# A change to a kernel

A Trainium2 kernel in raw Bass. Each change is traced through the code before it is run; then its result is given, and at the end why.

## The inputs

From the reference program:

~~~python
kernel_name = 'mk_prb_d1_jaxref_r8_1df775'
_drawn_inputs = setup_inputs
def setup_inputs(seed: int=0):
    np.random.seed(seed)
    _w = jnp.asarray
    def _L0_attn_setup():
        import jax, jax.numpy as jnp
        import numpy as np
        B, T, D, H = (4, 256, 128, 16)
        HD = D // H
        EPS = 1e-05
        NEG = 10000000000.0
        key = jax.random.key(seed)
        k1, k2, k3 = jax.random.split(key, 3)
        return {'target': jax.random.normal(k1, (B, T, D), dtype=jnp.float32), 'w_qkv': jax.random.normal(k2, (D, 3 * D), dtype=jnp.float32) * 0.02, 'w_proj': jax.random.normal(k3, (D, D), dtype=jnp.float32) * (0.02 / np.sqrt(24.0)), 'b_proj': jnp.zeros((D,), dtype=jnp.float32), 'ln_gamma': jnp.ones((D,), dtype=jnp.float32), 'ln_beta': jnp.zeros((D,), dtype=jnp.float32)}
    _L0_attn_in = _L0_attn_setup()
    def _L0_ffn_setup():
        import jax, jax.numpy as jnp
        import numpy as np
        E, D, MULT, K = (8, 128, 4, 2)
        B, S = (4, 256)
        H = MULT * D
        key = jax.random.key(seed)
        k0, k1, k2, k3 = jax.random.split(key, 4)
        x = jax.random.normal(k0, (B, S, D), dtype=jnp.float32)
        Wr = jax.random.normal(k1, (E, D), dtype=jnp.float32) * D ** (-0.5)
        W1 = jax.random.normal(k2, (E, D, H), dtype=jnp.float32) * D ** (-0.5)
        b1 = jnp.zeros((E, H), dtype=jnp.float32)
        W2 = jax.random.normal(k3, (E, H, D), dtype=jnp.float32) * H ** (-0.5)
        b2 = jnp.zeros((E, D), dtype=jnp.float32)
        return {'x': x, 'Wr': Wr, 'W1': W1, 'b1': b1, 'W2': W2, 'b2': b2}
    _L0_ffn_in = _L0_ffn_setup()
    _d = {'L0_attn_target': _L0_attn_in['target'], 'L0_attn_w_qkv': _L0_attn_in['w_qkv'], 'L0_attn_w_proj': _L0_attn_in['w_proj'], 'L0_attn_b_proj': _L0_attn_in['b_proj'], 'L0_attn_ln_gamma': _L0_attn_in['ln_gamma'], 'L0_attn_ln_beta': _L0_attn_in['ln_beta'], 'L0_ffn_Wr': _L0_ffn_in['Wr'], 'L0_ffn_W1': _L0_ffn_in['W1'], 'L0_ffn_b1': _L0_ffn_in['b1'], 'L0_ffn_W2': _L0_ffn_in['W2'], 'L0_ffn_b2': _L0_ffn_in['b2']}
    _x0 = _d['L0_attn_target']
    _d['L0_attn_target'] = jax.random.normal(jax.random.fold_in(jax.random.key(seed), 1), (32, 256, 128), dtype=_x0.dtype)
    del _x0
    return _d
def setup_inputs(seed=0):
    import zlib
    import numpy as np
    out = dict(_drawn_inputs(seed))
    spreads = {'L0_attn_b_proj': (0.0, 0.1),
     'L0_attn_ln_gamma': (1.0, 0.2),
     'L0_attn_ln_beta': (0.0, 0.1),
     'L0_ffn_b1': (0.0, 0.544),
     'L0_ffn_b2': (0.0, 0.371)}
    factors = {'L0_attn_w_qkv': 8.0, 'L0_attn_w_proj': 8.0}
    for name, (base, spread) in spreads.items():
        noise = np.random.default_rng([zlib.crc32(name.encode()), seed]).standard_normal(out[name].shape)
        drawn = base * np.exp(spread * noise) if base else spread * noise
        out[name] = jnp.asarray(drawn.astype(out[name].dtype))
    for name, factor in factors.items():
        out[name] = (out[name] * factor).astype(out[name].dtype)
    return out
~~~

## The kernel

This version passes the check below. Parts that the changes do not touch are left out, as marked.

~~~python
from contextlib import ExitStack
import concourse.bass as bass
from concourse import mybir
F32 = mybir.dt.float32
F16 = mybir.dt.float16
BF16 = mybir.dt.bfloat16
I32 = mybir.dt.int32
U32 = mybir.dt.uint32
ALU = mybir.AluOpType
ACT = mybir.ActivationFunctionType
AX = mybir.AxisListType
P = 128
def attention_and_moe(nc, x, w_qkv, w_proj, b_proj, gamma, beta, w_router, w1, b1, w2, b2, out):
    B, T, D = x.shape
    E, _, HID = w1.shape
    H = 16
    HD = D // H
    QT = T // P
    NT = B * QT
# ... lines 20 to 22 left out
    SHIFT_ROW = 3
    LN_EPS = 1e-5
    SCALE = 1.0 / HD ** 0.5
    SHIFT_UNIT = 64.0
# ... lines 27 to 33 stand in the diff
    assert D == P and QT == 2 and HD == 8 and G * J == H and ROWS == 4 * HD
    ctx = ExitStack()
    with ctx:
        def sb(name, shape, dt=F32):
            return ctx.enter_context(nc.sbuf_tensor(name, shape, dt))
# ... lines 39 to 45 stand in the diff
        xn_all = xn_rows[:, :, 0:D]
        xnT16 = sb("xnT16", [P, B, 2, T], F16)
        ident = sb("ident", [P, P])
        ident16 = sb("ident16", [P, P], F16)
# ... lines 50 to 53 left out
        wr = sb("wr", [E, D])
        wr16 = sb("wr16", [P, 2, E], F16)
# ... lines 56 to 94 left out
        best = sb("best", [P, 2, NT], BF16)
# ... lines 96 to 106 left out
        BITS = (E - 1).bit_length()
        UNROLL = 8
        FIELDS = UNROLL + 2
        RUNS = NS // UNROLL + 1
        assert NS % UNROLL == 0 and FIELDS * BITS < 31
        padded_experts = sb("padded_experts", [P, UNROLL * RUNS + 2])
        packed = sb("packed", [P, 2, RUNS])
        packed_i = sb("packed_i", [P, 2, RUNS], I32)
        slot = sb("slot", [P, 2, NT])
        slot_i = sb("slot_i", [P, NT, 2], U32)
        fill = sb("fill", [P, NS * S // P // 16, SW])
        past = fill[:, :, :].rearrange("p r d -> p (r d)")[:, 0:NS * E].rearrange("p (t e) -> p t e", e=E)
        w_parts = xnT16[:, :, :, :].rearrange("p b w q -> p (b w q)").rearrange("p (w x) -> p w x", w=4)
        w1_parts = w_parts[:, 0:2, :].rearrange("p w (e h) -> p w e h", e=E)
        w2_parts = w_parts[:, 2:4, :].rearrange("p w (e c d) -> p w e c d", e=E, c=HC)
        b1_all = sb("b1_all", [P, E, HC])
        b2_twice = sb("b2_twice", [2, E, D])
        b2_high, b2_parts = (split[:, 4 * u:4 * u + 4, :].rearrange("p r q -> p (r q)").rearrange("p (e d) -> p e d", e=E)
                             for u in range(2))
        minus_row = sb("minus_row", [2, 1])
        xg = fill[:, 0:8, :].rearrange("p (b t) d -> p b t d", b=4)
        xgT = xgT_raw[:, :].bitcast(F16).rearrange("p (b w s) -> p b w s", b=2, w=2)
        hT = probs[:, 0:2, :].rearrange("p b (c s) -> p b c s", s=S)
# ... lines 130 to 141 stand in the diff
        x_loaded = [sem(f"x_loaded{c}") for c in range(2 * CHUNKS)]
        weights_loaded = sem("weights_loaded")
        consts = sem("consts")
        prep = sem("prep")
# ... lines 146 to 177 left out
        res_ready = sem("res_ready")
# ... lines 179 to 187 left out
        sent = [sem(f"sent{u}") for u in range(2)]
# ... lines 189 to 196 left out
        h_parts_ready = sem("h_parts_ready")
        y_filled = sem("y_filled")
        b2_ready = sem("b2_ready")
# ... lines 200 to 209 stand in the diff
        USES = [
            ("maxA", "m0", MAXIMA), ("maxB", "m1", MAXIMA), ("misc", "qk", PROJECT),
            ("head", "o1", FINISH), ("maxA", "m2", MAXIMA), ("maxB", "m3", MAXIMA),
            ("misc", "v", MAXIMA), ("maxA", "m4", MAXIMA), ("wide0", "s0", SOFT),
            ("maxB", "m5", MAXIMA), ("wide1", "s1", SOFT), ("misc", "oT0", FINISH),
            ("maxA", "m6", MAXIMA), ("maxB", "m7", MAXIMA), ("wide0", "s2", SOFT),
            ("misc", "oT1", FINISH), ("maxA", "m8", MAXIMA), ("maxB", "m9", MAXIMA),
            ("head", "onT", FINISH), ("wide1", "s3", SOFT), ("maxA", "m10", MAXIMA),
            ("wide0", "s4", SOFT), ("maxB", "m11", MAXIMA), ("head", "o0", SOFT),
            ("misc", "shift", MAXIMA), ("wide1", "s5", SOFT), ("head", "proj", FINISH),
        ]
        LAST_AFTER, SUM_AFTER, SEND_AFTER = "shift", "s0", ("m0", "s2")
        TAIL = 24
        assert (TAIL - STAGES + 1) % 2 == 0
        SCORES = [(0, (0,)), (0, (1,)), (1, (0, 1)), (0, (2,)), (0, (3,)), (1, (2, 3))]
        def has(s, stage):
            return 0 <= s - stage < B if isinstance(s, int) else True
        def use(s, what):
            name = next(n for n, w, _ in USES if w == what)
            mine = [(w, h) for n, w, h in USES if n == name]
# ... lines 230 to 236 left out
        def room(eng, s, what):
            name, before = use(s, what)
            if not isinstance(before, int) or before > 0:
                eng.wait_ge(emptied[name], before)
            return buf(name), filled[name]
        def full(eng, s, what):
            name, before = use(s, what)
            eng.wait_ge(filled[name], before + 1)
            return buf(name), emptied[name]
        def made(eng, s, what):
            name, before = use(s, what)
            eng.wait_ge(emptied[name], before + 1)
        def later(eng, sem_, count, when):
            if when:
                eng.wait_ge(sem_, count)
        def beyond(s, n):
            return s > n if isinstance(s, int) else True
        def steps(eng, step, after=((), ()), first_tile=None, written_out=False):
            experts = None
            first_whole = STAGES - 1 if not written_out else TAIL
            count = TAIL - first_whole
            for s in range(1, first_whole):
                step(s, s % 2)
                for other in after[s] if s < len(after) else ():
                    other()
            if count:
                with eng.Fori(0, count // 2) as i:
                    for k in range(2):
                        step(i * 2 + (first_whole + k), k)
            for s in range(first_whole + count, B + STAGES - 1):
                if s == B + 2 and first_tile:
                    experts = first_tile()
                step(s, s % 2)
            return experts
        def experts_of(eng, i):
            return eng.value_load(packed_i[0:1, 0, bass.ds(i, 1)], min_val=0, max_val=(1 << FIELDS * BITS) - 1)
        def expert_of(experts, k, back):
            return (experts >> BITS * (k + 2 - back)) & (E - 1)
        def tiles(eng, step, load=True, experts=None, begun=0):
            for s in range(begun, UNROLL):
                step(s, s, experts)
            with eng.Fori(0, NS // UNROLL - 1) as i:
                experts = experts_of(eng, i + 1) if load else None
                for k in range(UNROLL):
                    step(i * UNROLL + (UNROLL + k), k, experts)
            experts = experts_of(eng, NS // UNROLL) if load else None
            step(NS, 0, experts)
            step(NS + 1, 1, experts)
        def first(s):
            return s < NS if isinstance(s, int) else True
        def hides(s):
            return 1 <= s <= NS if isinstance(s, int) else True
# ... lines 289 to 303 left out
        def second(s):
            return s >= 2 if isinstance(s, int) else True
# ... lines 306 to 320 left out
        def wait_normed(eng, g):
            if g < ACT_GROUPS:
                eng.wait_ge(normed_act, g + 1)
            else:
                eng.wait_ge(normed_dve, g - ACT_GROUPS + 1)
        block = ctx.enter_context(nc.Block())
        @block.sync
        def _(sp):
            xt = x.rearrange("b (t p) d -> p (b t) d", p=P)
            for c in range(2 * CHUNKS):
                cols = slice(c * TC // 2, (c + 1) * TC // 2)
                sp.dma_start(x_all[:, cols, :], xt[:, cols, :]).then_inc(x_loaded[c], 16)
            def load_piece(i):
                w = w1[2 * i:2 * i + 2].rearrange("e p h -> p e h") if i < PIECES // 2 else \
                    w2[2 * i - PIECES:2 * i + 2 - PIECES].rearrange("e (c p) d -> p (e c) d", p=P)
                sp.dma_start(piece[i % 2].rearrange("p (a b) -> p a b", b=w.shape[2]), w).then_inc(piece_loaded[i % 2], 16)
            def fill_slots():
                sp.wait_ge(fill_ready, 1)
                xs = x_slots.rearrange("(c p r) d -> c p (r d)", c=16, p=P)
                for c in range(16):
                    sp.dma_start(xs[c, :, :], fill[:, :, :].rearrange("p r d -> p (r d)")).then_inc(slots_filled, 16)
                with nc.allow_non_contiguous_dma(reason="biases by hidden unit, once"):
                    sp.dma_start(b1_all[:, :, :], b1.rearrange("e (c p) -> p e c", p=P)).then_inc(expert_weights, 16)
                sp.dma_start(b2_twice[:, :, :], b2.rearrange("(o e) d -> o e d", o=1).to_broadcast([2, E, D])).then_inc(expert_weights, 16)
                for i in range(2):
                    load_piece(i)
            def load_half(b, par, h):
                gs = slice(2 * h, 2 * h + 2)
                qr = qk_rows[par, 0, :, :, :].rearrange("(g j d) t q -> j (d t) g q", g=G, j=J)
                kr = qk_rows[par, 1, :, :, :].rearrange("(g jd) t q -> (jd t) g q", g=G)
                for j in range(J):
# ... lines 352 to 357 stand in the diff
                        sp.wait_ge(piece_low, i - 1)
                        load_piece(i)
                if has(s, MAXIMA):
                    b = s - MAXIMA
                    if has(s - 1, SOFT):
                        name, before = use(s - 1, "s5")
                        sp.wait_ge(filled[name], before + 1)
                    sp.wait_ge(rows_stored, b * 16 + 16)
                    sp.nop(nofuse=True)
                    load_half(b, 1 - par, 1)
                if isinstance(s, int) and s == MAXIMA:
                    fill_slots()
                if has(s, PROJECT):
                    made(sp, s, "qk")
                    sp.nop(nofuse=True)
                    sp.wait_ge(qk_high_ready, s + 1)
                    sp.nop(nofuse=True)
                    sp.dma_start(qk_rows[par, :, :, :, :].rearrange("c p t q -> p c (t q)"),
                                 split[:, :, :].rearrange("p (c t) q -> p c (t q)", c=2)).then_inc(rows_stored, 16)
                    if has(s, SOFT):
                        name, before = use(s, "s2")
                        sp.wait_ge(filled[name], before + 1)
                    sp.wait_ge(rows_stored, s * 16 + 16)
                    sp.nop(nofuse=True)
                    load_half(s, par, 0)
                if has(s, MAXIMA):
                    b = s - MAXIMA
                    made(sp, s, "shift")
                    sp.nop(nofuse=True)
# ... lines 387 to 395 stand in the diff
            sp.wait_ge(packing, EXPERTS_PACKED)
            def tile(s, k, experts):
                quad = k % 4
                if not first(s):
                    return
# ... lines 401 to 414 stand in the diff
            pool.memset(eps[:, :], LN_EPS).then_inc(consts, 1)
            pool.memset(padded_experts[:, :], 0.0).then_inc(consts, 1)
            pool.memset(split[:, :, :], 0.0).then_inc(consts, 1)
            pool.memset(ident[:, :], 0.0).then_inc(consts, 1)
            pool.memset(ident16[:, :], 0.0).then_inc(consts, 1)
            pool.memset(mask16[:, :], 0.0).then_inc(consts, 1)
            pool.memset(half[:, :], -0.5).then_inc(consts, 1)
            pool.memset(ones[:, :], 1.0).then_inc(consts, 1)
            pool.memset(ones16[:, :], 1.0).then_inc(consts, 1)
            pool.memset(one_rows[:, :], 1.0).then_inc(consts, 1)
            pool.memset(after16[:, :], 0.0).then_inc(consts, 1)
            pool.wait_ge(consts, 12)
            pool.affine_select(out=head_edge[:, :], in_=head_edge[:, :], compare_op=ALU.not_equal, fill=1.0, base=0,
                               pattern=[[-HD, H]], channel_multiplier=1).then_inc(consts, 1)
            pool.affine_select(out=ident[:, :], in_=ident[:, :], compare_op=ALU.not_equal, fill=1.0, base=0,
                               pattern=[[-1, P]], channel_multiplier=1).then_inc(consts, 1)
            pool.affine_select(out=ident16[:, :], in_=ident16[:, :], compare_op=ALU.not_equal, fill=MASKED, base=0,
                               pattern=[[-1, P]], channel_multiplier=1).then_inc(consts, 1)
            pool.affine_select(out=mask16[:, :], in_=mask16[:, :], compare_op=ALU.is_ge, fill=-MASKED, base=0,
                               pattern=[[-1, P]], channel_multiplier=1).then_inc(consts, 1)
            pool.affine_select(out=after16[:, :], in_=after16[:, :], compare_op=ALU.is_gt, fill=-1.0, base=0,
                               pattern=[[1, P]], channel_multiplier=-1).then_inc(consts, 1)
            pool.iota(order[:, :], pattern=[[-1, E]], base=E, channel_multiplier=0,
# ... lines 438 to 452 stand in the diff
                pool.wait_ge(var_ready, c + 1)
                pool.tensor_tensor(rstd[:, begin:end], var[:, begin:end], half[:, 0:end - begin], ALU.pow).then_inc(rstd_ready, 1)
                if c == 1:
                    pool.wait_ge(w_high, 1)
                    pool.tensor_tensor(w16[:, 1, :], wqkv[:, :], w16[:, 0, :], ALU.subtract).then_inc(w_low, 1)
# ... lines 458 to 464 stand in the diff
                wait_normed(pool, 2 * c + 1)
                pool.tensor_tensor(x_all[:, tiles_, :], x_all[:, tiles_, :],
                                   beta_bc[:, :].rearrange("p (o d) -> p o d", o=1).to_broadcast([P, NT // BETA_PARTS, D]), ALU.add).then_inc(offset_ready, 1)
            def send_tile(t):
                for c in range(2):
                    pool.indirect_dma_start(out=x_slots, out_offset=bass.IndirectOffsetOnAxis(ap=slot_i[:, t, c:c + 1], axis=0),
                                            in_=xn_rows[:, t, :], in_offset=None).then_inc(sent[t % 2], 16)
            def mask(s, u):
                made(pool, s, f"s{u}")
                pool.nop(nofuse=True)
                n, width = (J, T) if SCORES[u][0] == 0 else (2 * J, P)
                part = probs[:, u, :].rearrange("p (j q) -> p j q", q=width)[:, :, 0:P]
                pool.affine_select(out=part, in_=part, compare_op=ALU.is_ge, fill=0.0, base=0,
                                   pattern=[[0, n], [1, P]], channel_multiplier=-1).then_inc(probs_ready, 1)
            def sums(s):
                b = s - FINISH
                if has(s - 1, FINISH):
                    made(pool, s - 1, "proj")
                pool.tensor_tensor(xpb[:, :, :], xn_all[:, bass.ds(b * QT, QT), :],
                                   bproj_bc[:, :].rearrange("p (o d) -> p o d", o=1).to_broadcast([P, QT, D]), ALU.add).then_inc(xpb_ready, 1)
            def step(s, par):
                if isinstance(s, int) and s == SEND:
                    pool.wait_ge(slots_filled, 256)
                    pool.wait_ge(route, ROUTE_DONE)
                for _, what, stage_ in USES:
                    if what[0] == "s" and what != "shift" and has(s, SOFT):
# ... lines 491 to 493 left out
                    if what == SUM_AFTER and has(s, FINISH):
                        sums(s)
                if has(s, FINISH):
                    b = s - FINISH
# ... lines 498 to 512 stand in the diff
            act.dma_start(wp[:, :], w_proj).then_inc(weights_loaded, 16)
            act.dma_start(wr[:, :], w_router).then_inc(weights_loaded, 16)
            act.dma_start(bproj_bc[:, :], b_proj.rearrange("(o d) -> o d", o=1).to_broadcast([P, D])).then_inc(weights_loaded, 16)
            act.dma_start(gamma_bc[:, :], gamma.rearrange("(o d) -> o d", o=1).to_broadcast([P, D])).then_inc(weights_loaded, 16)
            act.dma_start(beta_bc[:, :], beta.rearrange("(o d) -> o d", o=1).to_broadcast([P, D])).then_inc(weights_loaded, 16)
# ... lines 518 to 520 left out
            act.activation(wr16[:, 0, :], bank["head"][:, 0:E], ACT.Copy, scale=ROUTER_SCALE).then_inc(wr_high, 1)
# ... lines 522 to 524 left out
            def exp_of_logits():
                act.wait_ge(less_top, 2)
                act.activation(prob[:, :, :], prob[:, :, :], ACT.Exp, scale=1.0 / ROUTER_SCALE).then_inc(exp_router, 1)
                act.activation(top[:, 1, :], top[:, 1, :], ACT.Exp, scale=1.0 / ROUTER_SCALE).then_inc(exp_router, 1)
            def copy(s, what, dst, cols, rows=P, scale=1.0):
                ps, empty = full(act, s, what)
                act.activation(dst, ps[0:rows, 0:cols], ACT.Copy, scale=scale).then_inc(empty, 1)
            def exp(s, u):
                ps, empty = full(act, s, f"s{u}")
                act.activation(probs[:, u, :], ps[:, :], ACT.Exp, scale=SCALE).then_inc(empty, 1)
            def step(s, par):
                for _, what, stage_ in USES:
# ... lines 537 to 542 left out
                    elif what == "v":
                        ps, empty = full(act, s, what)
                        act.activation(v_aug[:, 1 - par, :, :, 0:HD],
                                       ps[:, 0:QT * D].rearrange("p (t h d) -> p t h d", t=QT, h=H), ACT.Copy).then_inc(empty, 1)
# ... lines 547 to 559 left out
            def hidden(s, par, e, half_):
                act.wait_ge(h_filled, s * 2 + (half_ + 1))
                for c in range(HC // 2 * half_, HC // 2 * (half_ + 1)):
                    act.activation(hT[:, par, c, :], wide[par][:, S * c:S * (c + 1)], ACT.Gelu,
                                   bias=b1_all[:, bass.ds(e, 1), c:c + 1].rearrange("p a b -> p (a b)")).then_inc(h_ready, 1)
# ... lines 565 to 568 left out
            def tile(s, k, experts):
                quad = k % 4
                par = quad % 2
                if hides(s):
                    hidden(s - 1, 1 - par, expert_of(experts, k, 1), 0)
                if first(s):
                    act.wait_ge(xg_T_filled, s + 1)
                    act.activation(xgT[:, par, 0, :], bank[("maxA", "misc")[par]][:, 0:S], ACT.Copy).then_inc(xg_T_high, 1)
                if hides(s):
                    high_hidden(s - 1, 1 - par, 0)
                    hidden(s - 1, 1 - par, expert_of(experts, k, 1), 1)
# ... lines 580 to 591 stand in the diff
                experts = experts_of(act, 0)
                tile(0, 0, experts)
                return experts
            for g in range(GROUPS):
                if g < ACT_GROUPS:
                    if 4 * g in [begin for begin, _ in MOMENTS]:
                        act.wait_ge(moments_ready, [begin for begin, _ in MOMENTS].index(4 * g) + 1)
                    for t in range(4 * g, 4 * g + 4):
                        ins = act.activation(xn_all[:, t, :], x_all[:, t, :], ACT.Identity, bias=offset[:, t:t + 1], scale=rstd[:, t:t + 1])
                    ins.then_inc(normed_act, 1)
                if g > 0:
                    high_group(g - 1)
                if g == EARLY_AFTER:
                    step(0, 0)
# ... lines 606 to 620 stand in the diff
            def normalise_group(g):
                for t in range(4 * g, 4 * g + 4):
                    ins = V.tensor_scalar(xn_all[:, t, :], x_all[:, t, :], mean[:, t:t + 1], rstd[:, t:t + 1], ALU.subtract, ALU.mult)
                ins.then_inc(normed_dve, 1)
# ... lines 625 to 628 left out
            def low_router():
                dve.wait_ge(wr_high, 1)
                V.scalar_tensor_tensor(out=wr16[:, 1, :], in0=bank["head"][:, 0:E], scalar=ROUTER_SCALE, in1=wr16[:, 0, :],
                                       op0=ALU.mult, op1=ALU.subtract).then_inc(wr_low, 1)
            def tiles_moments(begin, end):
                for t in range(begin, end):
                    if t % 8 == 0:
                        dve.wait_ge(x_loaded[t // 8], 16)
                    V.bn_stats(stats[:, t, :], x_all[:, t, :]).then_inc(prep, 1)
            prep_count = 2
            def moments(c):
# ... lines 640 to 646 left out
                V.tensor_tensor(var[:, cols], se, so, ALU.add).then_inc(prep, 1)
                V.tensor_tensor(mean[:, cols], me, mo, ALU.add).then_inc(prep, 1)
                dve.wait_ge(prep, prep_count + 1)
                V.tensor_tensor(dev[:, cols], dev[:, cols], dev[:, cols], ALU.mult).then_inc(prep, 1)
                dve.wait_ge(prep, prep_count + 4)
                V.scalar_tensor_tensor(out=var[:, cols], in0=dev[:, cols], scalar=D / 4.0, in1=var[:, cols],
                                       op0=ALU.mult, op1=ALU.add).then_inc(prep, 1)
                dve.wait_ge(prep, prep_count + 5)
                V.scalar_tensor_tensor(out=var[:, cols], in0=var[:, cols], scalar=1.0 / D, in1=eps[:, 0:end - begin],
                                       op0=ALU.mult, op1=ALU.add).then_inc(var_ready, 1)
                prep_count += 5
            def offsets(c):
                cols = slice(*MOMENTS[c])
                dve.wait_ge(rstd_ready, c + 1)
                V.scalar_tensor_tensor(out=offset[:, cols], in0=mean[:, cols], scalar=-0.5, in1=rstd[:, cols],
                                       op0=ALU.mult, op1=ALU.mult).then_inc(moments_ready, 1)
            route_count = 0
            def then(ins):
                nonlocal route_count
                route_count += 1
                ins.then_inc(route, 1)
                dve.wait_ge(route, route_count)
# ... lines 669 to 672 left out
            def picks():
# ... lines 674 to 676 left out
                for c in range(2):
                    of = (logits, others)[c]
                    then(V.tensor_reduce(top[:, c, :], of[:, :, :], axis=AX.X, op=ALU.max))
                    then(V.tensor_tensor(is_top16[:, :, :], of[:, :, :], over_experts(top[:, c, :]), ALU.is_equal))
                    then(V.tensor_tensor(key16[:, :, :], is_top16[:, :, :], over_tiles(order16[:, :], NT), ALU.mult))
                    then(V.tensor_reduce(best[:, c, :], key16[:, :, :], axis=AX.X, op=ALU.max))
                    then(V.tensor_tensor(pick16[:, c, :, :], over_tiles(order16[:, :], NT), over_experts(best[:, c, :]), ALU.is_equal))
                    if c == 0:
                        then(V.scalar_tensor_tensor(out=others[:, :, :].rearrange("p t e -> p (t e)"),
                                                    in0=pick16[:, 0, :, :].rearrange("p t e -> p (t e)"), scalar=-FAR,
                                                    in1=wide[0][:, 0:NT * E], op0=ALU.mult, op1=ALU.add))
                assert route_count == ROUTE_PICKED + 1, route_count
            def places():
# ... lines 690 to 696 stand in the diff
                then(V.tensor_scalar(padded_i[:, :], padded[:, :], float(S - 1), None, ALU.add))
                then(V.tensor_scalar(padded_i[:, :], padded_i[:, :], S.bit_length() - 1, None, ALU.logical_shift_right))
                then(V.tensor_scalar(padded[:, :], padded_i[:, :], float(S), None, ALU.mult))
                then(V.tensor_tensor_scan(ends[:, :], ones[:, 0:E], padded[:, :], 0.0, ALU.mult, ALU.add))
                then(V.tensor_tensor(padded[:, :], ends[:, :], padded[:, :], ALU.subtract))
                for e in range(E):
                    V.tensor_tensor_scan(place[:, :, e], ones[:, :], total.rearrange("p (t e) -> p t e", e=E)[:, :, e],
                                         padded[:, e:e + 1], ALU.mult, ALU.add).then_inc(route, 1)
                    route_count += 1
                dve.wait_ge(exp_router, 2)
                then(V.tensor_reduce(red[:, :], prob[:, :, :], axis=AX.X, op=ALU.add))
                then(V.tensor_tensor(rank[:, :, :], wide[1][:, 0:512].rearrange("p (t e) -> p t e", e=E), place[:, :, :], ALU.add))
                for c in range(2):
                    V.tensor_tensor((others, place)[c][:, :, :], pick16[:, c, :, :], rank[:, :, :], ALU.mult).then_inc(route, 1)
# ... lines 711 to 714 left out
                for c in range(2):
                    V.tensor_reduce(slot[:, c, :], (others, place)[c][:, :, :], axis=AX.X, op=ALU.add).then_inc(route, 1)
# ... lines 717 to 755 left out
            def normalise(s, t):
# ... lines 757 to 759 left out
                dve.wait_ge(rden_ready, (s - FINISH) * 2 + (t + 1))
                V.tensor_tensor(o_n[:, t, :, :], heads[:, :, 0:HD],
                                rden[:, :].rearrange("p (h o) -> p h o", o=1).to_broadcast([P, H, HD]), ALU.mult).then_inc(empty, 1)
# ... lines 763 to 768 left out
            def add_and_measure(s):
# ... lines 770 to 772 left out
                V.tensor_tensor(x2[:, :, :], ps[:, 0:QT * D].rearrange("p (t d) -> p t d", t=QT), xpb[:, :, :], ALU.add).then_inc(empty, 1)
# ... lines 774 to 781 left out
                V.tensor_scalar(mv2[:, :, 1], mv2[:, :, 1], LN_EPS, None, ALU.add).then_inc(mv2_ready, 1)
            def last(s):
                b = s - LAST
                for t in range(QT):
                    V.scalar_tensor_tensor(out=y2[:, t, :], in0=x2[:, t, :], scalar=mv2[:, t, 0:1], in1=gamma_bc[:, :],
                                           op0=ALU.subtract, op1=ALU.mult).then_inc(y2_ready, 1)
                dve.wait_ge(rstd2_ready, b * 1 + 1)
                for t in range(QT):
                    dve.wait_ge(y2_ready, b * 2 + (t + 1))
                    mine = x_all[:, bass.ds(b * QT + t, 1), :].rearrange("p a d -> p (a d)")
                    V.scalar_tensor_tensor(out=mine, in0=y2[:, t, :], scalar=rstd2[:, t:t + 1], in1=mine,
                                           op0=ALU.mult, op1=ALU.add).then_inc(res_ready, 1)
            def step(s, par):
# ... lines 795 to 816 left out
            def split_b2():
                dve.wait_ge(rows_stored, 16 * B)
# ... lines 819 to 822 left out
                V.scalar_tensor_tensor(out=b2_parts[0:2, :, :], in0=b2_high[0:2, :, :], scalar=minus_row[:, :], in1=b2_twice[:, :, :],
                                       op0=ALU.mult, op1=ALU.add).then_inc(b2_ready, 1)
# ... lines 825 to 833 left out
                                ALU.subtract).then_inc(h_parts_ready, 1)
            def tile(s, k, experts):
                quad = k % 4
# ... lines 837 to 852 stand in the diff
            tiles_moments(0, 8)
            moments(0)
            tiles_moments(8, 12)
# ... lines 856 to 879 left out
            V.tensor_scalar(mean[:, cols], mean[:, cols], 0.5, None, ALU.mult).then_inc(prep, 1)
# ... lines 881 to 885 left out
            for g in range(GROUPS - ACT_GROUPS + 5, GROUPS):
                low_group(g)
            picks()
# ... lines 889 to 906 stand in the diff
                pe.wait_ge(x_low, g + 1)
                for t in range(4 * g, 4 * g + 4):
                    for n_, (xp, wp_) in enumerate(PRODUCTS):
# ... lines 910 to 920 left out
            def step(s, par):
# ... lines 922 to 1026 left out
            def all_emptied(names):
                for name in names:
                    pe.wait_ge(emptied[name], B * sum(n == name for n, _, _ in USES))
            def tile(s, k, experts):
                quad = k % 4
                par = quad % 2
                e_2, e_1 = expert_of(experts, k, 2), expert_of(experts, k, 0)
                if first(s):
                    pe.wait_ge(xg_loaded[quad], (s - quad) * 4 + 16)
                    later(pe, xg_T_ready, s - 1, beyond(s, 1))
                    for t in range(2):
                        last = nc.tensor.transpose(bank[("maxA", "misc")[par]][:, P * t:P * (t + 1)], xg[:, quad, t, 0:D], ident[:, :])
                    last.then_inc(xg_T_filled, 1)
                if second(s):
                    later(pe, y_ready, s * 2 - 6, beyond(s, 3))
                    results = bank[("head", "maxB")[par]]
                    for t in range(2):
                        M(results[:, D * t:D * (t + 1)], one_rows[:, :], b2_parts[:, bass.ds(e_2, 1), :].rearrange("p a d -> p (a d)"),
                          start=(t == 0), stop=False, skip_group_check=True)
                    for c in range(HC):
                        if c % 2 == 0:
                            pe.wait_ge(h_parts_ready, s * 2 + (c // 2 - 3))
                        for t in range(2):
                            for n_, (hp, wp_) in enumerate(PRODUCTS):
                                last = M(results[:, D * t:D * (t + 1)], hT_parts[:, par, hp, c, P * t:P * (t + 1)],
                                         w2_parts[:, wp_, bass.ds(e_2, 1), c, :].rearrange("p a d -> p (a d)"),
                                         start=False, stop=(c == HC - 1 and n_ == 2), skip_group_check=True)
                    last.then_inc(y_filled, 1)
                if first(s):
                    pe.wait_ge(xg_T_ready, s + 1)
                    for c in range(HC):
                        for n_, (wp_, xp) in enumerate(PRODUCTS):
                            last = M(wide[par][:, S * c:S * (c + 1)], w1_parts[:, wp_, bass.ds(e_1, 1), P * c:P * (c + 1)].rearrange("p a d -> p (a d)"),
                                     xgT[:, par, xp, :], start=(n_ == 0), stop=(n_ == 2))
                        if c % 2 == 1:
                            last.then_inc(h_filled, 1)
            def first_tile():
# ... lines 1064 to 1067 left out
                experts = experts_of(pe, 0)
# ... lines 1069 to 1087 left out
            experts = steps(pe, step, after=((), (count_picks,)), first_tile=first_tile)
# ... lines 1089 to 1109 left out
~~~

## The check

Each version is built for the chip and then run in the instruction-level simulator with its race detector on. The run must end, and the outputs must be finite and agree with the reference within bounds. A version can fail by a data race, a semaphore race, a deadlock, NaN or inf, wrong values, a read of memory that it has not written, or a refusal by the build. The simulator fills memory that was never written with NaN and refuses most reads of bytes that still belong to an earlier tile.

## Change 1, to the kernel above

~~~diff
--- before.py
+++ after.py
@@ -27,7 +27,7 @@
     MASKED = 32768.0
     S = 2 * P
     NS = B * T * 2 // S + E
-    SW = D + 5
+    SW = D + 4
     NOWHERE = float(1 << 29)
     CHUNKS = 4
     TC = NT // CHUNKS
@@ -39,7 +39,7 @@
         def sem(name):
             return ctx.enter_context(nc.semaphore(name))
         qk_rows = nc.dram_tensor("qk_rows", [2, 2, P, 4, T], F16).ap()
-        parts_dram = nc.dram_tensor("parts_dram", [2 * B * T + NS * S, D], F32).ap()
+        out_rows = out.rearrange("b t d -> (b t) d")
         x_slots = nc.dram_tensor("x_slots", [NS * S, SW], F32).ap()
         x_all = sb("x_all", [P, NT, D])
         xn_rows = sb("xn_rows", [P, NT, SW])
@@ -130,12 +130,8 @@
         hT_parts = probs[:, 2:4, :].bitcast(F16).rearrange("p b (w c s) -> p b w c s", w=2, s=S)
         Y_BUFS, DEST_BUFS = 4, 8
         y = o_T[:, :, :].rearrange("p b (t d) -> p b t d", d=D)
-        spare_row = sb("spare_row", [P, NS * 2])
         dest = sb("dest", [P, DEST_BUFS, 2], I32)
-        chosen = sb("chosen", [P, DEST_BUFS, 2, 2])
-        LAST_CHUNKS, PART_BUFS = 8, 4
-        LC = NT // LAST_CHUNKS
-        parts = xn_rows[:, :, :].rearrange("p t d -> p (t d)")[:, 0:NT * D].rearrange("p (b t d) -> p b t d", b=PART_BUFS, d=2 * D)
+        chosen = sb("chosen", [P, DEST_BUFS, 2])
         wide = [ctx.enter_context(nc.psum_tensor(f"wide{i}", [P, 1024], F32)) for i in range(2)]
         logits = wide[0][:, 0:NT * E].rearrange("p (t e) -> p t e", e=E)
         bank = {n: ctx.enter_context(nc.psum_tensor(f"bank_{n}", [P, 512], F32)) for n in ("maxA", "maxB", "head", "misc")}
@@ -200,10 +196,7 @@
         xg_used = sem("xg_used")
         y_ready = sem("y_ready")
         placed = [sem(f"placed{u}") for u in range(DEST_BUFS)]
-        parts_loaded = [sem(f"parts_loaded{u}") for u in range(PART_BUFS)]
-        parts_added = sem("parts_added")
-        out_ready = sem("out_ready")
-        out_stored = sem("out_stored")
+        out_begun = sem("out_begun")
         PROJECT, MAXIMA, SOFT, FINISH, LAST = range(5)
         SEND = SOFT
         STAGES = 5
@@ -352,6 +345,11 @@
                     rows = slice(ROWS * j, ROWS * (j + 1))
                     sp.dma_start(q_diag[rows, par, gs, j, :], qr[j, :, gs, :]).then_inc(half_loaded[h], 16)
                 sp.dma_start(k_cat[:, par, gs, :], kr[:, gs, :]).then_inc(half_loaded[h], 16)
+            def begin_out(b):
+                sp.wait_ge(res_ready, b * QT + QT)
+                sp.nop(nofuse=True)
+                sp.dma_start(out[bass.ds(b, 1), :, :].rearrange("a (t p) d -> p (a t) d", p=P),
+                             x_all[:, bass.ds(b * QT, QT), :]).then_inc(out_begun, 16)
             def step(s, par):
                 for i in pieces(s):
                     if i >= 2:
@@ -387,9 +385,11 @@
                     for j in range(J):
                         row = ROWS * j + SHIFT_ROW
                         sp.dma_start(q_diag[row:row + 1, 1 - par, :, j, :], shift_T[G * j:G * (j + 1), :]).then_inc(shift_loaded, 16)
-            sp.wait_ge(consts, 25)
+                if has(s - 1, FINISH):
+                    begin_out(s - 1 - FINISH)
+            sp.wait_ge(consts, 23)
             step(0, 0)
-            sp.wait_ge(consts, 28)
+            sp.wait_ge(consts, 26)
             steps(sp, step)
             for u in range(2):
                 sp.wait_ge(sent[u], 32 * (NT // 2))
@@ -401,14 +401,9 @@
                 later(sp, xg_used, s * 2 - 6, beyond(s, 3))
                 sp.nop(nofuse=True)
                 sp.dma_start(xg[:, quad, :, :], x_slots[bass.ds(s * S, S), :].rearrange("(t p) d -> p t d", p=P)).then_inc(xg_loaded[quad], 16)
+                if isinstance(s, int) and s == 2:
+                    begin_out(B - 1)
             tiles(sp, tile, load=False)
-            for u in range(DEST_BUFS):
-                sp.wait_ge(placed[u], 32 * (NS // DEST_BUFS))
-            both = parts_dram[0:2 * B * T, :].rearrange("(t p c) d -> p t (c d)", p=P, c=2)
-            for c in range(LAST_CHUNKS):
-                if c >= PART_BUFS:
-                    sp.wait_ge(out_ready, c - PART_BUFS + 1)
-                sp.dma_start(parts[:, c % PART_BUFS, :, :], both[:, LC * c:LC * (c + 1), :]).then_inc(parts_loaded[c % PART_BUFS], 16)
         @block.gpsimd
         def _(pool):
             pool.memset(head_edge[:, :], 0.0).then_inc(consts, 1)
@@ -438,15 +433,14 @@
                       allow_small_or_imprecise_dtypes=True).then_inc(consts, 1)
             pool.iota(tile_start[:, :], pattern=[[S, NS]], base=0, channel_multiplier=0,
                       allow_small_or_imprecise_dtypes=True).then_inc(consts, 1)
-            pool.iota(xn_rows[:, :, D + 1], pattern=[[2 * P, NT]], base=0, channel_multiplier=2,
+            pool.iota(xn_rows[:, :, D + 1], pattern=[[P, NT]], base=0, channel_multiplier=1,
                       allow_small_or_imprecise_dtypes=True).then_inc(consts, 1)
-            pool.memset(xn_rows[:, :, D + 3], 1.0).then_inc(consts, 1)
+            for u in range(DEST_BUFS):
+                pool.memset(dest[:, u, :], 0).then_inc(placed[u], 1)
             pool.iota(minus_row[:, :], pattern=[[0, 1]], base=0, channel_multiplier=-1,
                       allow_small_or_imprecise_dtypes=True).then_inc(consts, 1)
-            pool.iota(spare_row[:, :], pattern=[[P, NS * 2]], base=2 * B * T, channel_multiplier=1,
-                      allow_small_or_imprecise_dtypes=True).then_inc(consts, 1)
             pool.memset(fill[:, :, :], 0.0).then_inc(consts, 1)
-            pool.wait_ge(consts, 24)
+            pool.wait_ge(consts, 22)
             pool.memset(fill[:, :, D + 1], NOWHERE).then_inc(fill_ready, 1)
             pool.memset(q_diag[:, 0, :, :, :], 0.0).then_inc(consts, 1)
             for c, (begin, end) in enumerate(MOMENTS):
@@ -458,7 +452,7 @@
                     pool.memset(q_diag[:, 1, :, :, :], 0.0).then_inc(consts, 1)
                 elif c == 2:
                     pool.memset(v_aug[:, :, :, :, :], 0.0).then_inc(consts, 1)
-                    pool.wait_ge(consts, 27)
+                    pool.wait_ge(consts, 25)
                     pool.memset(v_aug[:, :, :, :, HD:HD + 1], 1.0).then_inc(consts, 1)
             for c in range(BETA_PARTS):
                 tiles_ = slice(NT // BETA_PARTS * c, NT // BETA_PARTS * (c + 1))
@@ -498,15 +492,40 @@
                     pool.wait_ge(mv2_ready, b * 3 + 3)
                     pool.tensor_tensor(rstd2[:, :], mv2[:, :, 1], half[:, 0:QT], ALU.pow).then_inc(rstd2_ready, 1)
             steps(pool, step, written_out=True)
-            def tile(s, k, experts):
-                if second(s):
-                    of = (k - 2) % DEST_BUFS
-                    pool.wait_ge(y_ready, s * 2 - 2)
+            pool.wait_ge(out_begun, 16 * B)
+            EVEN = sum((E - 1) << BITS * j for j in range(0, FIELDS - 1, 2))
+            ODD = sum((E - 1) << BITS * j for j in range(1, FIELDS - 1, 2))
+            def changes_at(i):
+                experts = experts_of(pool, i)
+                steps_up = (experts >> BITS) - (experts & (EVEN + ODD))
+                return (steps_up & EVEN) + EVEN, (steps_up & ODD) + ODD
+            def tile(s, k, changes):
+                if hides(s):
+                    u = s - 1
+                    of = (k - 1) % DEST_BUFS
+                    if beyond(u, 0):
+                        whole = changes[k % 2] >> (BITS * (k + 1) - 5) & 32 if BITS * (k + 1) > 5 else changes[k % 2] << (5 - BITS * (k + 1)) & 32
+                        for back in range(1, Y_BUFS):
+                            if beyond(u, back - 1):
+                                before = (k - 1 - back) % DEST_BUFS
+                                rounds = (s - k) * 4 - (0 if k >= 1 + back else 32)
+                                pool.wait_ge(placed[before], whole + (rounds + 1))
+                    pool.wait_ge(y_ready, u * 2 + 2)
                     pool.nop(nofuse=True)
                     for t in range(2):
-                        pool.indirect_dma_start(out=parts_dram, out_offset=bass.IndirectOffsetOnAxis(ap=dest[:, of, t:t + 1].bitcast(U32), axis=0),
-                                                in_=y[:, of % Y_BUFS, t, :], in_offset=None).then_inc(placed[of], 16)
-            tiles(pool, tile, load=False)
+                        pool.indirect_dma_start(out=out_rows, out_offset=bass.IndirectOffsetOnAxis(ap=dest[:, of, t:t + 1].bitcast(U32), axis=0),
+                                                in_=y[:, of % Y_BUFS, t, :], in_offset=None, bounds_check=B * T - 1, oob_is_err=False,
+                                                compute_op=ALU.add).then_inc(placed[of], 16)
+            changes = changes_at(0)
+            for s in range(UNROLL):
+                tile(s, s, changes)
+            with pool.Fori(0, NS // UNROLL - 1) as i:
+                changes = changes_at(i + 1)
+                for k in range(UNROLL):
+                    tile(i * UNROLL + (UNROLL + k), k, changes)
+            tile(NS, 0, changes_at(NS // UNROLL))
+            for u in range(DEST_BUFS):
+                pool.wait_ge(placed[u], 32 * (NS // DEST_BUFS) + 1)
         @block.scalar
         def _(act):
             act.dma_start(wqkv[:, :], w_qkv).then_inc(weights_loaded, 16)
@@ -580,12 +599,12 @@
                 if second(s):
                     of = (k - 2) % DEST_BUFS
                     before = (k - 2 - Y_BUFS) % DEST_BUFS
-                    later(act, placed[before], (s - k) * 4 + (32 if k >= 2 + Y_BUFS else 0), beyond(s, 1 + Y_BUFS))
+                    later(act, placed[before], (s - k) * 4 + (33 if k >= 2 + Y_BUFS else 1), beyond(s, 1 + Y_BUFS))
                     act.wait_ge(xg_used, s * 2 - 2)
                     act.wait_ge(y_filled, s - 1)
                     for t in range(2):
                         act.activation(y[:, of % Y_BUFS, t, :], bank[("head", "maxB")[par]][:, D * t:D * (t + 1)], ACT.Copy,
-                                       scale=chosen[:, of, t, 0:1]).then_inc(y_ready, 1)
+                                       scale=chosen[:, of, t:t + 1]).then_inc(y_ready, 1)
             def first_tile():
                 act.wait_ge(expert_weights, 32)
                 act.wait_ge(packing, EXPERTS_PACKED)
@@ -606,15 +625,10 @@
             high_group(GROUPS - 1)
             experts = steps(act, step, after=((), (exp_of_logits,)), first_tile=first_tile)
             tiles(act, tile, experts=experts, begun=1)
-            for c in range(LAST_CHUNKS):
-                act.wait_ge(out_ready, c + 1)
-                act.dma_start(out.rearrange("b (t p) d -> p (b t) d", p=P)[:, LC * c:LC * (c + 1), :],
-                              x_all[:, LC * c:LC * (c + 1), :]).then_inc(out_stored, 16)
-            act.wait_ge(out_stored, 16 * LAST_CHUNKS)
         @block.vector
         def _(dve):
             V = nc.vector
-            dve.wait_ge(consts, 23)
+            dve.wait_ge(consts, 21)
             V.tensor_reduce(is_edge[:, :], head_edge[:, :], axis=AX.X, op=ALU.max).then_inc(prep, 1)
             dve.wait_ge(prep, 1)
             V.tensor_scalar(split[:, 7, :], split[:, 7, :], is_edge[:, :], SHIFT_UNIT, ALU.add, ALU.mult).then_inc(prep, 1)
@@ -690,7 +704,7 @@
                 nonlocal route_count
                 V.tensor_tensor(prob[:, :, :], logits[:, :, :], over_experts(top[:, 0, :]), ALU.subtract).then_inc(less_top, 1)
                 V.tensor_tensor(top[:, 1, :], top[:, 1, :], top[:, 0, :], ALU.subtract).then_inc(less_top, 1)
-                then(V.tensor_scalar(xn_rows[:, :, D + 4], best[:, 0, :], -1.0, float(E), ALU.mult, ALU.add))
+                then(V.tensor_scalar(xn_rows[:, :, D + 3], best[:, 0, :], -1.0, float(E), ALU.mult, ALU.add))
                 dve.wait_ge(route_counts, 1)
                 total = wide[1][:, 512:1024]
                 then(V.tensor_reduce(padded[:, :], total.rearrange("p (t e) -> p e t", e=E), axis=AX.X, op=ALU.add))
@@ -837,16 +851,16 @@
                 par = quad % 2
                 if first(s):
                     dve.wait_ge(xg_loaded[quad], (s - quad) * 4 + 16)
-                    V.scalar_tensor_tensor(out=chosen[:, k, :, :], in0=xg[:, quad, :, D + 4:D + 5].to_broadcast([P, 2, 2]),
-                                           scalar=padded_experts[:, bass.ds(s + 2, 1)], in1=xg[:, quad, :, D + 2:D + 4],
+                    V.scalar_tensor_tensor(out=chosen[:, k, :], in0=xg[:, quad, :, D + 3],
+                                           scalar=padded_experts[:, bass.ds(s + 2, 1)], in1=xg[:, quad, :, D + 2],
                                            op0=ALU.not_equal, op1=ALU.mult).then_inc(choosing, 1)
                     dve.wait_ge(choosing, s + 1)
-                    V.tensor_tensor(chosen[:, k, :, :], chosen[:, k, :, :], xg[:, quad, :, D:D + 2], ALU.add).then_inc(xg_used, 1)
+                    V.tensor_tensor(chosen[:, k, :], chosen[:, k, :], xg[:, quad, :, D], ALU.add).then_inc(xg_used, 1)
                     dve.wait_ge(xg_T_high, s + 1)
                     V.tensor_tensor(xgT[:, par, 1, :], bank[("maxA", "misc")[par]][:, 0:S], xgT[:, par, 0, :], ALU.subtract).then_inc(xg_T_ready, 1)
-                    later(dve, placed[k], (s - k) * 4, beyond(s, DEST_BUFS - 1))
+                    dve.wait_ge(placed[k], (s - k) * 4 + 1)
                     dve.wait_ge(xg_used, s * 2 + 1)
-                    V.tensor_tensor(dest[:, k, :], chosen[:, k, :, 1], spare_row[:, bass.ds(s * 2, 2)], ALU.min).then_inc(xg_used, 1)
+                    V.tensor_copy(dest[:, k, :], xg[:, quad, :, D + 1]).then_inc(xg_used, 1)
                 if hides(s):
                     low_hidden(s - 1, 1 - par, 0)
                     low_hidden(s - 1, 1 - par, 1)
@@ -889,18 +903,11 @@
             dve.wait_ge(offset_ready, BETA_PARTS)
             steps(dve, step, after=((), (places,)), first_tile=lambda: tile(0, 0, None))
             tiles(dve, tile, load=False, begun=1)
-            for c in range(LAST_CHUNKS):
-                mine = parts[:, c % PART_BUFS, :, :]
-                here = x_all[:, LC * c:LC * (c + 1), :]
-                dve.wait_ge(parts_loaded[c % PART_BUFS], 16 * (c // PART_BUFS + 1))
-                V.tensor_tensor(mine[:, :, 0:D], mine[:, :, 0:D], mine[:, :, D:2 * D], ALU.add).then_inc(parts_added, 1)
-                dve.wait_ge(parts_added, c + 1)
-                V.tensor_tensor(here, here, mine[:, :, 0:D], ALU.add).then_inc(out_ready, 1)
         @block.tensor
         def _(pe):
             M = nc.tensor.matmul
             pe.wait_ge(weights_loaded, 96)
-            pe.wait_ge(consts, 23)
+            pe.wait_ge(consts, 21)
             nc.tensor.transpose(bank["head"][:, 0:E], wr[:, :], ident[0:E, 0:E]).then_inc(wrT_filled, 1)
             PRODUCTS = ((0, 0), (0, 1), (1, 0))
             def router(g):
~~~

### Trace

**1. The hunks.**
- `SW` goes from 133 to 132, which resizes `x_slots`, `xn_rows`, `fill` and `xg`.
- `parts_dram` is replaced by the view `out_rows`.
- `spare_row` and `parts` are removed, and `chosen` becomes `[P, 8, 2]`.
- The tail semaphores are replaced by `out_begun`.
- SP gains `begin_out`, a store of `x_all` to `out`, called in `step` and in `tile` at s == 2. The SP tail is removed, and its `consts` waits go 25→23 and 28→26.
- Pool: column D+1 becomes the token row. Two `consts` increments are dropped, eight `dest` memsets each add 1 to `placed[u]`, and the waits go 24→22 and 27→25.
- The Pool `tile` scatters with add into `out_rows`, one step earlier, with waits on `placed` computed from expert changes.
- ACT: the `placed` threshold rises by 1, the `chosen` index changes, and the tail is removed.
- DVE: `consts` 21, expert id in column D+3, new `chosen` and `dest`, `placed` +1, tail removed.
- PE: `consts` 21.

**2. `consts`.** The twelve memsets, five selects and two iotas give 19. The D+1 iota gives 20, `minus_row` 21 and `fill` 22. The wait for 21 covers `minus_row`, and 22 covers `fill`. The later increments give 23 to 26, matching every new constant. These increments come from Pool instructions in issue order, as before the change.

**3. Shapes.** B = 4, NT = 8 would break `t // 8` chunking and `TAIL = 24`; the input `(32, 256, 128)` is taken as delivered, so B = 32, NT = 64, NS = 64 + 8 = 72, RUNS = 10. `fill` has 72·256/128/16 = 9 rows of 132, so 1188 values. `past` needs 576 and `xg` needs 8 rows, so both fit. Columns D and D+2 are written in lines 711 to 714, which are left out and unchanged. Column D+3 is written in `places` before later `route` increments, and Pool sends after `ROUTE_DONE`.

**4. `begin_out`.** `last` adds QT = 2 to `res_ready` per batch, so batch b waits for 2b+2.
- SP steps run to s = B+STAGES−2 = 35. `has(s-1, FINISH)` holds for s−4 in 0..31, so s = 4..35 gives b = 0..31.
- That already includes b = 31, and `tile` at s == 2 calls `begin_out(B - 1)` again. The question is whether that makes 33 stores.
- It depends on which steps `steps` visits. `first_whole` = 4 and count = 20, so the loop covers 4..23 and the tail covers `range(24, B + STAGES - 1)` = 24..35.
- At s = 35, `has(34, 3)` tests 31 < 32, which is true, so `begin_out(31)` is issued.

**5. Test of B.** The code reads 512 columns as `(t e)` with E = 8 in `wide[1][:, 0:512]`, which gives NT = 64 and B = 32. So batch 31 is stored by step 35 and again by tile 2, for a total of 33·16 = 528 on `out_begun`.

**6. Is `res_ready` = 64 reachable at step 35?** `last(s)` uses b = s − LAST = s − 4, so b = 31 falls at s = 35, the final step of the range. The DVE `step` lines that call `last` are left out. `LAST_AFTER` places it inside the step, and `has(35, LAST)` is true. DVE runs `tile(0, 0, None)` before step B+2 = 34.
- That tile waits on `xg_loaded[0]` ≥ 16, which SP issues only in `tiles`, after all its steps.
- So DVE cannot reach step 34 until SP has finished step 35, waited on `sent` and `packing`, and issued tile 0's load.

**7. The cycle.** SP at step 34 calls `begin_out(30)` and waits for `res_ready` ≥ 62.
- DVE produces batch 30 in `last` at s − LAST = 30, which is s = 34.
- `steps` runs `first_tile()` when `s == B + 2`, before `step(34, …)`.
- `first_tile` for DVE is `tile(0, 0, None)`, whose first line is `dve.wait_ge(xg_loaded[quad], (s - quad) * 4 + 16)`, a wait for 16.
- The only printed increment of `xg_loaded` is SP's DMA in `tile`, which lies after SP's step 34 in program order.
- If `last(s)` is called with the step's own s, SP waits on DVE and DVE waits on SP.

**8. A check of that reading against the passing code.** `TAIL - STAGES + 1`, and `range(..., B + STAGES - 1)` with five stages 0..4, place LAST of batch b at step b+4. `last` itself subtracts LAST. In `begin_out(s - 1 - FINISH)`, s − 1 − 3 = s − 4, the same step number. So SP at step s asks for the batch that DVE finishes in its own step s.
- For s ≤ 33 this is satisfiable. The store sits at the end of SP's step, after `shift_loaded`. DVE's `last(s)` needs `rstd2_ready` of batch s−4, which Pool produces at step s−1 from FINISH work.
- For s = 34, SP needs 62, while DVE has reached only 60 after step 33 (b = 29) and then blocks on `xg_loaded[0]`.
- The call site of `last` is in lines 795 to 816, which are left out. A call `last(s + 1)` after FINISH is not shown, and the printed argument convention gives b = s − 4.
- The extra `begin_out(B - 1)` in tile 2 shows one batch deferred past the loads, but the printed condition defers none, and two batches (30 and 31) follow DVE's first tile.

**9. The remaining places: `out_begun`.** Were the cycle absent, 33 DMAs would add to one semaphore. Pool waits for 512, which the first 32 stores meet if the 33rd is not yet issued. The second store of batch 31 would then be unordered against the accumulating scatters into `out`. The Trainium skill, "DMA: Bandwidth & Descriptors", states that a plain write beside an accumulating DMA on the same bytes can lose data. That fault lies behind the hang in time.

**10. The `placed` counts.** Tile u adds 32 to `placed[u % 8]`, on top of 1 from the memset.
- At s = 2, k = 2, back = 1: before = 0 and rounds = 0, so the wait is 33 on an expert change and 1 otherwise.
- At s = 8, k = 0, back = 1: before = 6 and rounds = 0, which names tile 6's first use.
- The shift 3(k+1) − 5 moves bit 3k+3 to bit 5. That is the carry out of field k of `diff + 7`, set when the expert rises.
- The final wait is 32·9 + 1 = 289, which matches nine tiles per buffer.
- ACT at s = 6 waits for `placed[0]` ≥ 33 before reusing `y[0]`. DVE at s = 8 waits for 33 before rewriting `dest[0]`.

**11. Legality and values.** The accumulating indirect DMA is issued from GpSimd, as required. Padding rows carry 2^29, which fits int32 and is skipped by `bounds_check` with `oob_is_err=False`. Within one expert each token appears once, so the indices are unique.

**12. Forecast.** The SP–DVE cycle at step 34 holds on every schedule under the printed numbering. It is met before any scatter or the duplicate store. The run should stop with SP waiting for `res_ready` ≥ 62 and DVE waiting for `xg_loaded[0]`. The race on `out` ranks second.

Verdict before the run: it deadlocks (chance of passing: 14 in 100).

### Result

The version deadlocked.

~~~text
DeadlockException: Deadlock detected!
simulate(): machine quiescent with 16 timeline(s) still parked — deadlock:
  Core 0: SP waits for DVE, DVE waits for SP.
  The program has branches, so an instruction said to be still to come may never run.
  Core 0: SP is stuck at I-591 (EventSemaphore, just before kernel.py:351): res_ready (Sem155) is 60 and must be >= 62. DVE I-4896 (TensorScalarPtr, ker
~~~

## Trying a fix

Steps 7 and 8 name the cycle: SP at step 34 wants res_ready >= 62 for batch 30, while DVE stands at 60 in the first tile, whose load SP has yet to issue. Batches 30 and 31 must be stored after that load, once each.

~~~diff
--- before.py
+++ after.py
@@ -386,5 +386,5 @@
                         row = ROWS * j + SHIFT_ROW
                         sp.dma_start(q_diag[row:row + 1, 1 - par, :, j, :], shift_T[G * j:G * (j + 1), :]).then_inc(shift_loaded, 16)
-                if has(s - 1, FINISH):
+                if has(s - 1, FINISH) and not (isinstance(s, int) and s >= B + 2):
                     begin_out(s - 1 - FINISH)
             sp.wait_ge(consts, 23)
@@ -403,4 +403,5 @@
                 sp.dma_start(xg[:, quad, :, :], x_slots[bass.ds(s * S, S), :].rearrange("(t p) d -> p t d", p=P)).then_inc(xg_loaded[quad], 16)
                 if isinstance(s, int) and s == 2:
+                    begin_out(B - 2)
                     begin_out(B - 1)
             tiles(sp, tile, load=False)
~~~

SP now stores batches 0 to 29 in steps 4 to 33 and batches 30 and 31 after the loads of tiles 0 to 2, so DVE can leave its first tile and reach 62 and 64. The stores number 32, and Pool's wait for 512 covers all of them before the first scatter, which also removes the duplicate store. The remaining risk is the scatter path, which the hang hid: its expert-change waits and unique rows rest partly on left-out lines. Chance of passing: 84 in 100.

The patched version stopped with an error in the simulator.

~~~text
RuntimeError: Attempt to update semaphore #183 placed0 in software dma but it must start at 0 and instead its value is 1
~~~

### A second try, on top of the first

The run shows that the first fault is gone and another that it hid now shows. The message says that a software DMA must find `placed0` at 0, and it finds 1. The line `pool.memset(dest[:, u, :], 0).then_inc(placed[u], 1)` gives that 1, and the first scatter with `placed[of]` then adds 16. All eight `placed` semaphores carry the same slip. This repair lets software DMAs alone count on them; it also keeps a first increment that the waits at rounds 0 can count, so that increments of scatters in flight then come after a counted one. One small Pool DMA into each `dest` buffer supplies 16 in place of 1. The printed waits on `placed` therefore move from a base of 1 to 16.

~~~diff
--- before.py
+++ after.py
@@ -437,10 +437,10 @@
             pool.iota(xn_rows[:, :, D + 1], pattern=[[P, NT]], base=0, channel_multiplier=1,
                       allow_small_or_imprecise_dtypes=True).then_inc(consts, 1)
-            for u in range(DEST_BUFS):
-                pool.memset(dest[:, u, :], 0).then_inc(placed[u], 1)
             pool.iota(minus_row[:, :], pattern=[[0, 1]], base=0, channel_multiplier=-1,
                       allow_small_or_imprecise_dtypes=True).then_inc(consts, 1)
             pool.memset(fill[:, :, :], 0.0).then_inc(consts, 1)
             pool.wait_ge(consts, 22)
+            for u in range(DEST_BUFS):
+                pool.dma_start(dest[:, u, :].bitcast(F32), ident[:, 0:2]).then_inc(placed[u], 16)
             pool.memset(fill[:, :, D + 1], NOWHERE).then_inc(fill_ready, 1)
             pool.memset(q_diag[:, 0, :, :, :], 0.0).then_inc(consts, 1)
@@ -511,5 +511,5 @@
                                 before = (k - 1 - back) % DEST_BUFS
                                 rounds = (s - k) * 4 - (0 if k >= 1 + back else 32)
-                                pool.wait_ge(placed[before], whole + (rounds + 1))
+                                pool.wait_ge(placed[before], whole + (rounds + 16))
                     pool.wait_ge(y_ready, u * 2 + 2)
                     pool.nop(nofuse=True)
@@ -527,5 +527,5 @@
             tile(NS, 0, changes_at(NS // UNROLL))
             for u in range(DEST_BUFS):
-                pool.wait_ge(placed[u], 32 * (NS // DEST_BUFS) + 1)
+                pool.wait_ge(placed[u], 32 * (NS // DEST_BUFS) + 16)
         @block.scalar
         def _(act):
@@ -601,5 +601,5 @@
                     of = (k - 2) % DEST_BUFS
                     before = (k - 2 - Y_BUFS) % DEST_BUFS
-                    later(act, placed[before], (s - k) * 4 + (33 if k >= 2 + Y_BUFS else 1), beyond(s, 1 + Y_BUFS))
+                    later(act, placed[before], (s - k) * 4 + (48 if k >= 2 + Y_BUFS else 16), beyond(s, 1 + Y_BUFS))
                     act.wait_ge(xg_used, s * 2 - 2)
                     act.wait_ge(y_filled, s - 1)
@@ -860,5 +860,5 @@
                     dve.wait_ge(xg_T_high, s + 1)
                     V.tensor_tensor(xgT[:, par, 1, :], bank[("maxA", "misc")[par]][:, 0:S], xgT[:, par, 0, :], ALU.subtract).then_inc(xg_T_ready, 1)
-                    dve.wait_ge(placed[k], (s - k) * 4 + 1)
+                    dve.wait_ge(placed[k], (s - k) * 4 + 16)
                     dve.wait_ge(xg_used, s * 2 + 1)
                     V.tensor_copy(dest[:, k, :], xg[:, quad, :, D + 1]).then_inc(xg_used, 1)
~~~

Each `placed` semaphore now starts at 0 for its first DMA and ends at 16 + 32 * 9 = 304, which the last wait asks for. DVE waits for 16 before it writes `dest`, so the small copy is ordered before it and before the first scatter. The wait for 22 on `consts` covers `ident`. The new risks are the bitcast destination, and the race detector's view of accumulating scatters in flight together, which no run has reached yet. Chance of passing: 66 in 100.

The patched version passed the check.

The pass confirms the store order and, with only DMAs counting on `placed`, the scatter path in the simulator; the patched version was not run on a chip. Both faults are cured. Given up: Pool issues eight small copies in place of memsets, and SP waits for batches 30 and 31 before it loads tile 3. No run tested the five edits of the second try apart, so the need for a counted first increment is not proven.

## Why change 1 failed

The rule of the first fault comes from the code: each engine runs its waits in program order, so a wait may not stand ahead of a load that its producer needs first. The earlier kernel had the same `first_tile` placement, but no printed SP line waited on `res_ready`.

The second fault has another rule. The Trainium skill, "DMA: Bandwidth & Descriptors", asks for a semaphore dedicated to DMAs, which must be 0 at its first DMA use. Before the change the only printed increments of `placed` came from the scatters, 16 each, so the first of them found 0. The change let a compute instruction count there first.

A chip would hang on the first fault as well (not run): the Trainium skill, "Debugging Trainium Hangs", lists unsatisfiable semaphore waits as a cause.

The trace in hindsight. Step 7 decided the first fault, and step 8 gave both numbers of the message. Steps 6 to 8 rested on the left-out call of `last`; the value 60 settles that `last` takes the step's own s. Step 3 rested on left-out lines for columns D and D+2.

The counts of step 10 hold on a recount: at s = 8, k = 0, back = 1, `rounds` is (8 − 0)·4 − 32 = 0 and `before` is (−2) % 8 = 6. Steps 10 and 11 counted the memset's 1 and checked the scatter's legality, but did not ask whether a semaphore may hold 1 at its first software DMA; the first try's forecast missed this too. The duplicate store of step 9 is absent from the patched version.

To carry over. When a wait on another engine's progress is added to the loop of an engine that also issues loads later in its program, check the last trips against any work the producer runs early, such as a `first_tile` hook. If the awaited progress comes after that early work, and the early work waits for one of those later loads, the two engines block each other. Check also that a semaphore that software DMAs count on still stands at 0 when its first such DMA uses it.
